# Rescheduling of Vector-engine side work (second half of x, FFN scale/zero tables, mask bias, output-weight low halves) and of the SP queue order around the table write-back

A Trainium2 kernel in raw Bass, reviewed for correctness before it was run.

## The reference

~~~python
import numpy as np
import jax
import jax.numpy as jnp
def _softmax(x, axis=-1):
    return jax.nn.softmax(x, axis=axis)
def _gelu(x):
    return jax.nn.gelu(x, approximate=True)
def _silu(x):
    return jax.nn.silu(x)
def _sigmoid(x):
    return jax.nn.sigmoid(x)
def _layernorm(x, axis=-1, eps=1e-05):
    m = jnp.mean(x, axis=axis, keepdims=True)
    v = jnp.var(x, axis=axis, keepdims=True)
    return (x - m) / jnp.sqrt(v + eps)
def _scatter_add(tgt, idx, src, axis=0):
    return tgt.at[idx].add(src)
def _segment_sum(src, seg, n):
    return jax.ops.segment_sum(src, seg, n)
kernel_name = 'mk_decoder_postln_d1_seqx_r8_b2415b'
def setup_inputs(seed: int=0):
    np.random.seed(seed)
    _w = jnp.asarray
    def _rec_inputs():
        import jax
        import jax.numpy as jnp
        _rk = jax.random.key(seed)
        x = 7.22e-05 + 1 * jax.random.normal(jax.random.fold_in(_rk, 1), (8, 128, 512), jnp.float32)
        _lenS = 128 - jax.random.randint(jax.random.fold_in(_rk, 7), (8,), 0, max(1, 128 // 4) + 1, jnp.int32)
        _lenS2 = 128 - jax.random.randint(jax.random.fold_in(_rk, 8), (8,), 0, max(1, 128 // 4) + 1, jnp.int32)
        _ctx_4096P = jax.random.normal(jax.random.fold_in(_rk, 11), (8, 16, 512), jnp.float32)
        _ctx_4096c = jax.random.dirichlet(jax.random.fold_in(_rk, 511), 0.3 * jnp.ones((16,), jnp.float32), (8, 128))
        _ctx_4096t = jnp.einsum('bsk,bkd->bsd', _ctx_4096c, _ctx_4096P)
        _ctx_4096t = _ctx_4096t * jax.lax.rsqrt(jnp.mean(jnp.square(_ctx_4096t)) + 1e-12) * 0.953939
        ctx_4096 = 4.13588e-05 + 0.999923 * (_ctx_4096t + 0.3 * jax.random.normal(jax.random.fold_in(_rk, 611), (8, 128, 512), jnp.float32))
        _validS = jnp.arange(128)[None, :] < _lenS[:, None]
        _validS2 = jnp.arange(128)[None, :] < _lenS2[:, None]
        _causal = jnp.tril(jnp.ones((128, 128), dtype=bool))
        mask_BxSxS2_ff1 = jnp.where(jnp.ones((8, 128, 128), dtype=bool), 1.0, 0.0).astype(jnp.float32)
        return (x, ctx_4096, mask_BxSxS2_ff1)
    x, ctx_4096, mask_BxSxS2_ff1 = _rec_inputs()
    def _L0_attn_setup():
        import jax, jax.numpy as jnp
        import numpy as np
        import math
        B, L, D, H = (32, 64, 512, 32)
        HD = D // H
        key = jax.random.key(seed)
        ks = jax.random.split(key, 9)
        s = 1.0 / math.sqrt(D)
        return {'x': jax.random.normal(ks[0], (B, L, D), jnp.float32), 'Wq': jax.random.normal(ks[1], (D, D), jnp.float32) * s, 'bq': jax.random.normal(ks[2], (D,), jnp.float32) * s, 'Wk': jax.random.normal(ks[3], (D, D), jnp.float32) * s, 'bk': jax.random.normal(ks[4], (D,), jnp.float32) * s, 'Wv': jax.random.normal(ks[5], (D, D), jnp.float32) * s, 'bv': jax.random.normal(ks[6], (D,), jnp.float32) * s, 'Wo': jax.random.normal(ks[7], (D, D), jnp.float32) * s, 'bo': jax.random.normal(ks[8], (D,), jnp.float32) * s}
    _L0_attn_all = _L0_attn_setup()
    _L0_attn_in = {k: v for k, v in _L0_attn_all.items() if k in ('Wq', 'bq', 'Wk', 'bk', 'Wv', 'bv', 'Wo', 'bo')}
    del _L0_attn_all
    def _L0_xattn_setup():
        import jax, jax.numpy as jnp
        import numpy as np
        N_Q_HEADS = 32
        N_KV_HEADS = 8
        D_MODEL = 512
        D_K = 128
        D_V = 128
        ROPE_BASE = 10000.0
        def _rope(x):
            d = x.shape[-1]
            s = x.shape[2]
            inv_freq = 1.0 / ROPE_BASE ** (jnp.arange(0, d, 2, dtype=jnp.float32) / d)
            ang = jnp.arange(s, dtype=jnp.float32)[:, None] * inv_freq[None, :]
            cos = jnp.concatenate([jnp.cos(ang), jnp.cos(ang)], axis=-1)[None, None]
            sin = jnp.concatenate([jnp.sin(ang), jnp.sin(ang)], axis=-1)[None, None]
            x1, x2 = (x[..., :d // 2], x[..., d // 2:])
            rot = jnp.concatenate([-x2, x1], axis=-1)
            return x * cos + rot * sin
        key = jax.random.key(seed)
        ks = jax.random.split(key, 8)
        bs, s = (2, 128)
        inp = {'query': jax.random.normal(ks[0], (bs, s, D_MODEL), dtype=jnp.float32), 'key': jax.random.normal(ks[1], (bs, s, D_MODEL), dtype=jnp.float32), 'value': jax.random.normal(ks[2], (bs, s, D_MODEL), dtype=jnp.float32), 'mask': jnp.ones((bs, s, s), dtype=jnp.float32), 'wq': jax.random.normal(ks[3], (D_MODEL, N_Q_HEADS * D_K), dtype=jnp.float32) * 0.02, 'wk': jax.random.normal(ks[4], (D_MODEL, N_KV_HEADS * D_K), dtype=jnp.float32) * 0.02, 'wv': jax.random.normal(ks[5], (D_MODEL, N_KV_HEADS * D_V), dtype=jnp.float32) * 0.02, 'wo': jax.random.normal(ks[6], (N_Q_HEADS * D_V, D_MODEL), dtype=jnp.float32) * 0.02}
        return inp
    _L0_xattn_all = _L0_xattn_setup()
    _L0_xattn_in = {k: v for k, v in _L0_xattn_all.items() if k in ('wq', 'wk', 'wv', 'wo')}
    del _L0_xattn_all
    def _L0_ffn_setup():
        import jax, jax.numpy as jnp
        import numpy as np
        HIDDEN = 512
        INTER = 1376
        GROUPSIZE = 128
        PACK = 8
        def dequant_gptq(qweight, scales, zeros, groupsize):
            K = qweight.shape[0] * PACK
            N = qweight.shape[1]
            k = jnp.arange(K)
            q = qweight[k // PACK, :] >> (k % PACK * 4)[:, None] & 15
            n = jnp.arange(N)
            z = zeros[:, n // PACK] >> (n % PACK * 4)[None, :] & 15
            s = scales.astype(jnp.float32)
            zp = (z.astype(jnp.float32) + 1.0) * s
            g = k // groupsize
            return q.astype(jnp.float32) * s[g] - zp[g]
        key = jax.random.key(seed)
        ks = jax.random.split(key, 11)
        imax = 2147483647
        G_h = HIDDEN // GROUPSIZE
        G_i = (INTER + GROUPSIZE - 1) // GROUPSIZE
        x = (jax.random.normal(ks[0], (2, 256, HIDDEN), dtype=jnp.float32) * 0.5).astype(jnp.float16)
        return {'x': x, 'gate_qweight': jax.random.randint(ks[1], (HIDDEN // PACK, INTER), 0, imax, dtype=jnp.int32), 'gate_scales': (jax.random.uniform(ks[2], (G_h, INTER), dtype=jnp.float32) * 0.01 + 0.001).astype(jnp.float16), 'gate_zeros': jax.random.randint(ks[3], (G_h, INTER // PACK), 0, imax, dtype=jnp.int32), 'up_qweight': jax.random.randint(ks[4], (HIDDEN // PACK, INTER), 0, imax, dtype=jnp.int32), 'up_scales': (jax.random.uniform(ks[5], (G_h, INTER), dtype=jnp.float32) * 0.01 + 0.001).astype(jnp.float16), 'up_zeros': jax.random.randint(ks[6], (G_h, INTER // PACK), 0, imax, dtype=jnp.int32), 'down_qweight': jax.random.randint(ks[7], (INTER // PACK, HIDDEN), 0, imax, dtype=jnp.int32), 'down_scales': (jax.random.uniform(ks[8], (G_i, HIDDEN), dtype=jnp.float32) * 0.01 + 0.001).astype(jnp.float16), 'down_zeros': jax.random.randint(ks[9], (G_i, HIDDEN // PACK), 0, imax, dtype=jnp.int32)}
    _L0_ffn_all = _L0_ffn_setup()
    _L0_ffn_in = {k: v for k, v in _L0_ffn_all.items() if k in ('gate_qweight', 'gate_scales', 'gate_zeros', 'up_qweight', 'up_scales', 'up_zeros', 'down_qweight', 'down_scales', 'down_zeros')}
    del _L0_ffn_all
    return {'x': x, 'ctx_4096': ctx_4096, 'mask_BxSxS2_ff1': mask_BxSxS2_ff1, 'L0_attn_Wq': _L0_attn_in['Wq'], 'L0_attn_bq': _L0_attn_in['bq'], 'L0_attn_Wk': _L0_attn_in['Wk'], 'L0_attn_bk': _L0_attn_in['bk'], 'L0_attn_Wv': _L0_attn_in['Wv'], 'L0_attn_bv': _L0_attn_in['bv'], 'L0_attn_Wo': _L0_attn_in['Wo'], 'L0_attn_bo': _L0_attn_in['bo'], 'L0_xattn_wq': _L0_xattn_in['wq'], 'L0_xattn_wk': _L0_xattn_in['wk'], 'L0_xattn_wv': _L0_xattn_in['wv'], 'L0_xattn_wo': _L0_xattn_in['wo'], 'L0_ffn_gate_qweight': _L0_ffn_in['gate_qweight'], 'L0_ffn_gate_scales': _L0_ffn_in['gate_scales'], 'L0_ffn_gate_zeros': _L0_ffn_in['gate_zeros'], 'L0_ffn_up_qweight': _L0_ffn_in['up_qweight'], 'L0_ffn_up_scales': _L0_ffn_in['up_scales'], 'L0_ffn_up_zeros': _L0_ffn_in['up_zeros'], 'L0_ffn_down_qweight': _L0_ffn_in['down_qweight'], 'L0_ffn_down_scales': _L0_ffn_in['down_scales'], 'L0_ffn_down_zeros': _L0_ffn_in['down_zeros']}
def reference(x, ctx_4096, mask_BxSxS2_ff1, L0_attn_Wq, L0_attn_bq, L0_attn_Wk, L0_attn_bk, L0_attn_Wv, L0_attn_bv, L0_attn_Wo, L0_attn_bo, L0_xattn_wq, L0_xattn_wk, L0_xattn_wv, L0_xattn_wo, L0_ffn_gate_qweight, L0_ffn_gate_scales, L0_ffn_gate_zeros, L0_ffn_up_qweight, L0_ffn_up_scales, L0_ffn_up_zeros, L0_ffn_down_qweight, L0_ffn_down_scales, L0_ffn_down_zeros):
    import jax
    import jax.numpy as jnp
    def _L0_attn_ref(x, Wq, bq, Wk, bk, Wv, bv, Wo, bo):
        import jax, jax.numpy as jnp
        import numpy as np
        import math
        B, L, D, H = (32, 64, 512, 32)
        HD = D // H
        b, l, d = x.shape
        h, hd = (H, HD)
        q = (x @ Wq.T + bq).reshape(b, l, h, hd).transpose(0, 2, 1, 3)
        k = (x @ Wk.T + bk).reshape(b, l, h, hd).transpose(0, 2, 1, 3)
        v = (x @ Wv.T + bv).reshape(b, l, h, hd).transpose(0, 2, 1, 3)
        scores = jnp.einsum('bhqd,bhkd->bhqk', q, k) / math.sqrt(hd)
        causal = jnp.tril(jnp.ones((l, l), bool))
        scores = jnp.where(causal, scores, -jnp.inf)
        att = jax.nn.softmax(scores, axis=-1)
        out = jnp.einsum('bhqk,bhkd->bhqd', att, v)
        out = out.transpose(0, 2, 1, 3).reshape(b, l, d)
        return out @ Wo.T + bo
    def _L0_xattn_ref(query, key, value, mask, wq, wk, wv, wo):
        import jax, jax.numpy as jnp
        import numpy as np
        N_Q_HEADS = 32
        N_KV_HEADS = 8
        D_MODEL = 512
        D_K = 128
        D_V = 128
        ROPE_BASE = 10000.0
        def _rope(x):
            d = x.shape[-1]
            s = x.shape[2]
            inv_freq = 1.0 / ROPE_BASE ** (jnp.arange(0, d, 2, dtype=jnp.float32) / d)
            ang = jnp.arange(s, dtype=jnp.float32)[:, None] * inv_freq[None, :]
            cos = jnp.concatenate([jnp.cos(ang), jnp.cos(ang)], axis=-1)[None, None]
            sin = jnp.concatenate([jnp.sin(ang), jnp.sin(ang)], axis=-1)[None, None]
            x1, x2 = (x[..., :d // 2], x[..., d // 2:])
            rot = jnp.concatenate([-x2, x1], axis=-1)
            return x * cos + rot * sin
        bs, s, _ = query.shape
        g = N_Q_HEADS // N_KV_HEADS
        q = (query @ wq).reshape(bs, s, N_Q_HEADS, D_K).transpose(0, 2, 1, 3)
        k = (key @ wk).reshape(bs, s, N_KV_HEADS, D_K).transpose(0, 2, 1, 3)
        v = (value @ wv).reshape(bs, s, N_KV_HEADS, D_V).transpose(0, 2, 1, 3)
        q = _rope(q)
        k = _rope(k)
        scale = jnp.sqrt(jnp.float32(D_K))
        qg = q.reshape(bs, N_KV_HEADS, g, s, D_K)
        scores = jnp.einsum('bhgqd,bhkd->bhgqk', qg, k) / scale
        masked = jnp.where(mask[:, None, None].astype(bool), scores, -1000000000.0)
        w = jax.nn.softmax(masked, axis=-1)
        out = jnp.einsum('bhgqk,bhkd->bhgqd', w, v)
        out = out.reshape(bs, N_Q_HEADS, s, D_V).transpose(0, 2, 1, 3).reshape(bs, s, N_Q_HEADS * D_V)
        return out @ wo
    def _L0_ffn_ref(x, gate_qweight, gate_scales, gate_zeros, up_qweight, up_scales, up_zeros, down_qweight, down_scales, down_zeros):
        import jax, jax.numpy as jnp
        import numpy as np
        HIDDEN = 512
        INTER = 1376
        GROUPSIZE = 128
        PACK = 8
        def dequant_gptq(qweight, scales, zeros, groupsize):
            K = qweight.shape[0] * PACK
            N = qweight.shape[1]
            k = jnp.arange(K)
            q = qweight[k // PACK, :] >> (k % PACK * 4)[:, None] & 15
            n = jnp.arange(N)
            z = zeros[:, n // PACK] >> (n % PACK * 4)[None, :] & 15
            s = scales.astype(jnp.float32)
            zp = (z.astype(jnp.float32) + 1.0) * s
            g = k // groupsize
            return q.astype(jnp.float32) * s[g] - zp[g]
        B, S, H = x.shape
        x2 = x.reshape(-1, H).astype(jnp.float32)
        Wg = dequant_gptq(gate_qweight, gate_scales, gate_zeros, GROUPSIZE)
        Wu = dequant_gptq(up_qweight, up_scales, up_zeros, GROUPSIZE)
        Wd = dequant_gptq(down_qweight, down_scales, down_zeros, GROUPSIZE)
        gate = x2 @ Wg
        up = x2 @ Wu
        inter = gate * jax.nn.sigmoid(gate) * up
        out = (inter @ Wd).astype(jnp.float16)
        return out.reshape(B, S, H)
    x = _layernorm(x + _L0_attn_ref(x, L0_attn_Wq, L0_attn_bq, L0_attn_Wk, L0_attn_bk, L0_attn_Wv, L0_attn_bv, L0_attn_Wo, L0_attn_bo), axis=-1)
    x = _layernorm(x + _L0_xattn_ref(x, ctx_4096, ctx_4096, mask_BxSxS2_ff1, L0_xattn_wq, L0_xattn_wk, L0_xattn_wv, L0_xattn_wo), axis=-1)
    x = _layernorm(x + _L0_ffn_ref(x, L0_ffn_gate_qweight, L0_ffn_gate_scales, L0_ffn_gate_zeros, L0_ffn_up_qweight, L0_ffn_up_scales, L0_ffn_up_zeros, L0_ffn_down_qweight, L0_ffn_down_scales, L0_ffn_down_zeros), axis=-1)
    return x
_drawn_inputs = setup_inputs
def setup_inputs(seed=0):
    import zlib
    import numpy as np
    out = dict(_drawn_inputs(seed))
    spreads = {}
    factors = {'L0_attn_bq': 5.311, 'L0_attn_bk': 8.0, 'L0_xattn_wq': 2.794, 'L0_xattn_wk': 2.798}
    for name, (base, spread) in spreads.items():
        noise = np.random.default_rng([zlib.crc32(name.encode()), seed]).standard_normal(out[name].shape)
        drawn = base * np.exp(spread * noise) if base else spread * noise
        out[name] = jnp.asarray(drawn.astype(out[name].dtype))
    for name, factor in factors.items():
        out[name] = (out[name] * factor).astype(out[name].dtype)
    return out
~~~

## The kernel before

This version passed the check below.

Parts that the change does not touch are left out, as marked.

~~~python
from contextlib import ExitStack
import numpy as np
import concourse.bass as bass
from concourse import mybir
ALU = mybir.AluOpType
ACT = mybir.ActivationFunctionType
AX_X = mybir.AxisListType.X
F32 = mybir.dt.float32
F16 = mybir.dt.float16
BF16 = mybir.dt.bfloat16
I32 = mybir.dt.int32
U16 = mybir.dt.uint16
P = 128
NB, S, D = 8, 128, 512
T = NB * S
NK = D // P
HALF = 512
NHALF = T // HALF
BH = HALF // S
H1, HD1 = 32, 16
HC = P // HD1
ROWS = 2 * HD1
G, QH, DK = 8, 4, 128
INTER, GS, PACK = 1376, 128, 8
NI = -(-INTER // P)
IPAD = NI * P
NR = 3 * NI
EPS = 1e-5
E_X = 6
E_W = 8
E_QK = 6
E_V1 = 6
E_P = 8
E_Q2 = 9
E_V2 = 7
E_I = 3
NEG = -(2.0 ** 100)
BLOCKS = NK * NHALF
TILES1 = 2 * BH
STEPS1 = BLOCKS * TILES1
FIRST = -TILES1 - 4
PAIRED = (0, 1), (G - 2, G - 1)
ORDER = ([(0, 0), (1, 0), (0, 1), (1, 1)] + [(g, h) for g in range(2, G - 2) for h in range(NHALF)]
         + [(G - 2, 0), (G - 1, 0), (G - 2, 1), (G - 1, 1)])
T0 = STEPS1 + 6
IDLE = 16
STEPS = len(ORDER) * BH
END = T0 + STEPS
def fill_plan():
    plan = [(STEPS1 - 12, "k", (0,)), (STEPS1 - 11, "o", (0,)), (STEPS1 - 10, "o", (1,)), (STEPS1 - 9, "t", (0, 0))]
    plan += [(STEPS1 - 9, "o", (2,)), (STEPS1 - 8, "t", (0, 1)), (STEPS1 - 8, "o", (3,)), (STEPS1 - 7, "t", (0, 2))]
    plan += [(STEPS1 - 7, "v", (0,)), (STEPS1 - 6, "t", (0, 3))]
    plan += [(STEPS1 - 5 + h, "q", (0, h)) for h in range(QH)]
    plan += [(STEPS1 - 1, "k", (1,)), (STEPS1, "v", (1,))]
    plan += [(STEPS1 + 1, "q", (1, 0)), (STEPS1 + 2, "q", (1, 1)), (STEPS1 + 3, "q", (1, 2)), (STEPS1 + 5, "q", (1, 3))]
    plan += [(T0, "o", (4,)), (T0, "o", (5,)), (T0 + 1, "o", (6,)), (T0 + 1, "o", (7,))]
    plan += [(T0 + 2, "t", (0, 4)), (T0 + 2, "k", (2,)), (T0 + 2, "t", (0, 5)), (T0 + 3, "t", (0, 6)), (T0 + 3, "t", (0, 7))]
    plan += [(T0 + 4, "q", (2, 0)), (T0 + 4, "q", (2, 1)), (T0 + 5, "q", (2, 2)), (T0 + 6, "q", (2, 3)), (T0 + 6, "v", (2,))]
    for block in range(3, len(ORDER)):
        s = T0 + BH * (block - 1) - 1
        plan += [(s, "q", (block, 0)), (s, "k", (block,)), (s + 1, "q", (block, 1)), (s + 2, "q", (block, 2)),
                 (s + 3, "q", (block, 3)), (s + 3 if block < len(ORDER) - 1 else s + 4, "v", (block,))]
    plan += [(END - 5, "t", (1, 0)), (END - 5, "t", (1, 1)), (END - 4, "t", (1, 2)), (END - 3, "t", (1, 3))]
    plan.sort(key=lambda fill: fill[0])
    return plan
FILLS = fill_plan()
NF = len(FILLS)
ROPES = [f for f, (_, kind, _) in enumerate(FILLS) if kind in "qk"]
BLOCK_OF = {(g, h): n for n, (g, h) in enumerate(ORDER)}
def fills_at(t):
    return [f for f, fill in enumerate(FILLS) if fill[0] == t]
def turned_first(t):
    return [f for f in fills_at(t)[:2 if t == T0 + 3 else 1] if FILLS[f][1] == "t"]
def find_fill(kind, *what):
    return FILLS.index(next(f for f in FILLS if f[1] == kind and f[2] == what))
def ropes_before(f):
    return sum(1 for r in ROPES if r < f)
def first_fill(g):
    return min(f for f, (_, kind, what) in enumerate(FILLS) if kind in "kvq" and ORDER[what[0]][0] == g)
def last_fill(g):
    return max(f for f, (_, kind, what) in enumerate(FILLS) if kind in "kvq" and ORDER[what[0]][0] == g)
def last_merge(g):
    return BH * BLOCK_OF[(g, NHALF - 1)] + BH - 1
def weight_plan():
    qkv = {0: [39, 41, 42, 43, 44, 45], 1: [54, 55, 56, 57, 58, 59]}
    out = {0: [50, 52, 60, 61], 1: [T0 + 2, T0 + 3, T0 + 4, T0 + 5]}
    for g in range(2, G):
        s, room = FILLS[last_fill(g - 2)][0] + 1, FILLS[first_fill(g)][0] - FILLS[last_fill(g - 2)][0] - 1
        qkv[g] = [s + p for p in range(6)] if room >= 6 else [s, s, s + 1, s + 1, s + 2, s + 2]
        s = T0 + last_merge(g - 2) + 4
        out[g] = [s + h for h in range(QH)]
    return qkv, out
QKV_SLOT, OUT_SLOT = weight_plan()
FIRST_SCORES = {0: -4, 1: -2}
FIRST_EXPS = {0: -3, 1: -1}
W1_SLOT = {(2, 1): 1, (2, 2): 2, (3, 0): 7, (3, 1): 9, (3, 2): 10}
X_SLOT = {0: 10, 1: 12, 2: 14, 3: 15}
CTX_SLOT = {(1, 0): 11, (1, 1): 12, (1, 2): 20, (1, 3): 21, (0, 0): 25, (0, 1): 27, (0, 2): 29, (0, 3): 31}
POOL_WO1_SLOT = {0: 35, 1: 36, 2: 37}
WO1_SLOT = {3: 43}
TABLE_SLOT, MASK_SLOT, BIAS_SLOT, SCALES_SLOT = 18, 23, 17, 26
POOL_QKV, POOL_OUT = (0, 1), (0,)
APPLY_SLOT = {(0, b): FILLS[find_fill("o", b)][0] + 1 for b in range(NB)}
APPLY_SLOT.update({(1, b): T0 + BH * (BLOCK_OF[(G - 1, b // BH)]) + b % BH + 5 for b in range(NB)})
SHIFTED = [(0, b) for b in range(BH, NB)]
LATE_TURN = {APPLY_SLOT[(1, b)] + 1: b for b in range(BH, NB)}
NSPLIT = 4
CODED = [(i, h) for i in range(NSPLIT, NI) for h in range(NHALF)]
GATE_UP = [(i, 0) for i in range(NSPLIT)] + CODED
WOVEN = [(i, 1) for i in range(NSPLIT)]
PER_WOVEN = 3
CODE_BANK = 0, 1, 6, 7, 0, 1, 2, 3
WOVEN_BANK = 4, 5
GU_POS = {ih: n for n, ih in enumerate(GATE_UP)}
FIRST_LATE = min(n for n, (_, h) in enumerate(GATE_UP) if h == 1)
def is_coded(n):
    return GATE_UP[n][0] >= NSPLIT
def coded_before(n):
    return max(0, n - NSPLIT)
def woven_at(c, step):
    j = (c - 1 - step) // PER_WOVEN
    return [j] if 0 <= j < len(WOVEN) and (c - 1 - step) % PER_WOVEN == 0 else []
DOWN_EARLY = {4: END + 1, 5: END + 2}
EARLY_GU = {END: 1, END + 2: 2, END + 4: 3}
CODES_SLOT = {0: T0 + 26, 1: T0 + 48, 2: T0 + 49, 3: T0 + 53, 4: END, 5: END + 1}
WEIGHTS_SLOT = {0: T0 + 34, 1: T0 + 50, 2: T0 + 56, 3: END}
LOAD_CODES = {0: T0 + 4, 1: T0 + 6}
LOAD_CODES.update({i + 2: slot + 1 for i, slot in CODES_SLOT.items() if slot < T0 + 60})
GU_USE = {0: END, 1: END + 1, 2: END + 4, 3: END + 5}
DOWN_CODES = (7, 8, 9, 10)
DOWN_SPLIT = tuple(i for i in range(NI) if i not in DOWN_CODES)
LAST_TILE = {b: max(v for v in range(STEPS) if ORDER[v // BH][1] * BH + v % BH == b) for b in range(NB)}
def decoder_kernel(nc, x, xT, ctxT, mask, w1, woT, cols, bo, xwq, xwk, xwv, xwo,
                   fq, fs, fz, fc, stack_d, tables_d, ident_d, tri_d, cosq_d, sinq_d, cosk_d, sink_d, shq_d, shz_d, out):
    with ExitStack() as ctx:
        def sem(name):
            return ctx.enter_context(nc.semaphore(name))
        def sb(name, shape, dt, stack=ctx):
            return stack.enter_context(nc.sbuf_tensor(name, shape, dt))
        bank = [ctx.enter_context(nc.psum_tensor(f"bank{i}", [P, 512], F32)) for i in range(8)]
        res = sb("res", [P, NB, D], F32)
        aTh = sb("aTh", [P, NK, T], F16)
        aTl = sb("aTl", [P, NK, T], F16)
        prob = sb("prob", [P, 2, 512], F32)
        pT = sb("pT", [P, 2, 2, 512], F16)
        nmax = sb("nmax", [P, 2, 4], F32)
        ebias = sb("ebias", [P, 2, 4], F32)
        ident = sb("ident", [P, P], F32)
        identb = sb("identb", [P, P], BF16)
        tri = sb("tri", [P, P], BF16)
        mbias = sb("mbias", [P, NB, S], BF16)
        bcol = sb("bcol", [P, 3 * NK + HC], F32)
        bcols = sb("bcols", [P, 3, NK], F32)
        cosq = sb("cosq", [P, S], F32)
        sinq = sb("sinq", [P, S], F32)
        cosk = sb("cosk", [P, S], F32)
        sink = sb("sink", [P, S], F32)
        shq = sb("shq", [P, 1], U16)
        shz = sb("shz", [P, PACK], I32)
        rden1 = sb("rden1", [P, 2, HC], F32)
        den2 = sb("den2", [P, 2, QH], F32)
# ... lines 162 to 310 left out
        def _(sp):
# ... lines 312 to 325 left out
            def bring_keys(j):
# ... lines 327 to 329 left out
                for slot, part in enumerate((0, 1, 0)):
                    for side in range(2):
                        rows = slice(slot * ROWS + side * HD1, slot * ROWS + (side + 1) * HD1)
                        sp.dma_start(kstk[rows, j % 2, side, :, :],
                                     stack_d[j % 2, part].rearrange("(p s d) t -> s d p t", s=2, d=HD1)[side]
                                     ).then_inc(stack_in[j % 2], 16)
            def stack_rows(j):
                keep_rows(j, 0, k1_out, 2 * j - 1)
                keep_rows(j, 2, q1_out, 2 * j)
# ... lines 339 to 363 left out
                sp.dma_start(xos[:, :, :], xwo.rearrange("(h p) n -> p h n", p=P)[:, g * QH:(g + 1) * QH, :]).then_inc(xo_in, 16)
            def turn_probabilities(v):
                sp.wait_ge(c_pn_lo, v + 1)
                if v >= 2:
                    sp.wait_ge(c_pv, v - 1)
                else:
                    sp.wait_ge(pv_done, STEPS1)
                sp.dma_start_transpose(pT[:, v % 2, :, :].rearrange("p c (h q) -> p (c h) q", q=S),
                                       pn[:, v % 2, :, :].rearrange("p c k -> p (c k)")).then_inc(c_pT_in[v % 2], 16)
            def load_codes(i):
                if i == 0:
                    sp.wait_ge(fill_free, find_fill("o", NB - 1) + 1)
                if 2 <= i < DOWN_CODES[0] + 2:
                    sp.wait_ge(f_deq, i - 1)
                if i - 2 in DOWN_CODES:
                    sp.wait_ge(f_code, i - 2 - NSPLIT + 1)
                    sp.wait_ge(f_dcode, DOWN_CODES.index(i - 2) + 1)
                sp.dma_start(qst[:, i % 2, :].rearrange("p (m n) -> p m n", m=3),
                             fq[i].rearrange("m p n -> p m n")).then_inc(codes_in[i % 2], 16)
                sp.dma_start(tst[:, i % 2, :, :],
                             tables_d[:, 3 * i:3 * i + 3, :].rearrange("t m n -> t (m n)").partition_broadcast(P)).then_inc(codes_in[i % 2], 16)
                if i in DOWN_CODES:
                    sp.wait_ge(c_wo, STEPS)
                    sp.dma_start(wds[i][:, :], tables_d[1, 3 * i + 2, :].partition_broadcast(P)).then_inc(scales_in, 16)
            def load_first_w1(c, i):
                sp.dma_start(w1s[c][:, i, :, :], w1[c, i]).then_inc(w1_first[3 * c + i], 16)
            def load_ctx(half):
                sp.dma_start(xs[half][:, :, :],
                             ctxT.rearrange("(k p) t -> p k t", p=P)[:, :, half * HALF:(half + 1) * HALF]).then_inc(ctx_in[half], 16)
            load_first_w1(0, 0)
            for k in range(0, NK, 2):
                sp.dma_start(xs[0][:, k, :], xT[k * P:(k + 1) * P, 0:HALF]).then_inc(x_in[k], 16)
            load_first_w1(0, 1)
            load_first_w1(0, 2)
            for i in range(3):
                load_first_w1(1, i)
            for dst, src in ((ident, ident_d), (tri_f, tri_d)):
                sp.dma_start(dst[:, :], src).then_inc(early_in, 16)
            keep_first_keys()
            bring_keys(0)
            load_w1(2)
            stack_rows(1)
            sp.wait_ge(xT_lo, NK)
            sp.dma_start(xs[0][:, :, :], xT.rearrange("(k p) t -> p k t", p=P)[:, :, HALF:2 * HALF]).then_inc(x_late, 16)
            load_w1(3)
            sp.wait_ge(w1_lo, 6)
            load_ctx(1)
            for dst, src in ((cosq, cosq_d), (sinq, sinq_d), (cosk, cosk_d), (sink, sink_d), (shq, shq_d), (scol16, fc)):
                sp.dma_start(dst[:, :], src).then_inc(table_in, 16)
            stack_rows(2)
            sp.dma_start(res[:, :, :], x.rearrange("b t d -> t b d")).then_inc(res_in, 16)
            sp.dma_start(bo_bc[:, :], bo.partition_broadcast(P)).then_inc(res_in, 16)
            sp.dma_start(tz[:, :], fz).then_inc(codes_tab_in, 16)
            sp.dma_start(ts[:, :], fs).then_inc(codes_tab_in, 16)
            sp.dma_start(shz[:, :], shz_d).then_inc(codes_tab_in, 16)
            sp.dma_start(mask_f[:, :, :], mask.rearrange("b q k -> q b k")).then_inc(table_in, 16)
            sp.wait_ge(xT_lo, NHALF * NK)
            load_ctx(0)
            stack_rows(3)
            sp.dma_start(woTs[:, :, :], woT.rearrange("(k p) n -> p k n", p=P)).then_inc(wo1_in, 16)
            sp.wait_ge(tab_ready, 2)
            for t, src in enumerate((z1, sw)):
                sp.dma_start(tables_d[t], src[:, :]).then_inc(tab_out, 16)
            stack_rows(4)
            stack_rows(5)
            load_q(0)
            load_kv(0)
            stack_rows(6)
            sp.wait_ge(tab_out, 32)
            load_o(0)
            load_q(1)
            stack_rows(7)
            load_kv(1)
            load_o(1)
            for t in range(STEPS1 - 8, END + 1):
                if 1 <= t - T0:
                    turn_probabilities(t - T0 - 1)
                for g in range(2, G):
                    if QKV_SLOT[g - 1][3] + 1 == t:
                        load_q(g)
                    if QKV_SLOT[g - 1][5] + 1 == t:
                        load_kv(g)
                    if OUT_SLOT[g - 1][3] + 1 == t:
                        load_o(g)
                for i, slot in LOAD_CODES.items():
                    if slot == t:
                        load_codes(i)
            for i in range(len(LOAD_CODES), NI):
                load_codes(i)
            for b in range(NB - 1):
                sp.wait_ge(ln_out, 2 * NB + b + 1)
                sp.dma_start(out[b], res[:, b, :]).then_inc(out_done, 16)
            sp.wait_ge(ln_out, 3 * NB)
            sp.dma_start(out[NB - 1, :, 0:D // 2], res[:, NB - 1, 0:D // 2]).then_inc(out_done, 16)
            sp.wait_ge(out_done, 16 * (NB + 1))
        @block.gpsimd
        def _(pool):
            nc.gpsimd.memset(pT[:, 0, 0, :], 0.0).then_inc(idle_zero, 1)
            nc.gpsimd.memset(power[:, :], -0.5).then_inc(power_set, 1)
            pool.wait_ge(power_set, 1)
            pool.wait_ge(bias_in, 16)
            for side, done in enumerate((first_hi, first_lo)):
                pool.wait_ge(done, 1)
                head_keys(nc.gpsimd, 0, side).then_inc(zk_left, 1)
            pool.wait_ge(early_in, 32)
            nc.gpsimd.tensor_copy(identb[:, :], ident[:, :]).then_inc(consts_ready, 1)
            nc.gpsimd.tensor_copy(tri[:, :], tri_f[:, :]).then_inc(consts_ready, 1)
            def split_keys(j):
                pool.wait_ge(k1_f32, j + 1)
                pool.wait_ge(k1_out, 32 * j)
                if j == 1:
                    pool.wait_ge(zk_left, 2)
                    pool.wait_ge(zk_right, 2)
                nc.gpsimd.tensor_copy(k1h[:, :], qkf[:, 0, :]).then_inc(qk_hi, 1)
                pool.wait_ge(qk_hi, 2 * j - 1)
                nc.gpsimd.tensor_tensor(k1l[:, :], qkf[:, 0, :], k1h[:, :], ALU.subtract).then_inc(qk_lo, 1)
            def split_queries(j):
                pool.wait_ge(q1_f32, j + 1)
                pool.wait_ge(q1_out, 32 * j - 16)
                if j == 1:
                    pool.wait_ge(q1_first, 16)
                    pool.wait_ge(s_psum, 2)
                nc.gpsimd.tensor_copy(q1h[:, :], qkf[:, 1, :]).then_inc(qk_hi, 1)
                pool.wait_ge(qk_hi, 2 * j)
                nc.gpsimd.tensor_tensor(q1l[:, :], qkf[:, 1, :], q1h[:, :], ALU.subtract).then_inc(qk_lo, 1)
# ... lines 489 to 619 left out
            for t in range(FIRST, END + 7):
# ... lines 621 to 626 left out
                pieces(t)
                if BIAS_SLOT <= t < BIAS_SLOT + NB:
                    add_bias(t - BIAS_SLOT)
                if 1 <= v <= STEPS and t - 1 not in CODES_SLOT.values():
                    p_lo(v - 1)
# ... lines 632 to 652 left out
                for i in CODES_SLOT:
                    if CODES_SLOT[i] == t:
                        if v < STEPS:
                            p_lo(v)
                        scale_codes(i)
                if t == SCALES_SLOT:
                    pool.wait_ge(table_in, 112)
                    nc.gpsimd.tensor_copy(scol[:, :, :, :].rearrange("p i m k -> p (i m k)"), scol16[:, :]).then_inc(scol_ready, 1)
# ... lines 661 to 686 left out
        def _(act):
# ... lines 688 to 784 left out
            def late_turned_hi(b):
                act.wait_ge(late_psum, b - BH + 1)
                split_hi(aTh[:, :, b * S:(b + 1) * S], by_k(bank[4 + b % 2][:, :]), E_X).then_inc(late_hi, 1)
            def weight_pieces(t):
                for g in range(len(POOL_QKV), G):
                    for piece in range(6):
# ... lines 791 to 835 left out
            for t in range(FIRST, T0):
# ... lines 837 to 868 left out
                if t == 2:
                    w1_split_hi(2, 0)
                for k, slot in X_SLOT.items():
                    if slot == t:
                        x_split_hi(1, k)
                weight_pieces(t)
                bank_splits([f for f in fills_at(t) if f not in turned_first(t)])
                rotations(fills_at(t - 1))
# ... lines 877 to 954 left out
            for t in range(T0, END + 7):
# ... lines 956 to 976 left out
                rotations(fills_at(t - 1)[1 if v >= 1 else 0:])
                weight_pieces(t)
                bank_splits([f for f in fills_at(t)[:1] if FILLS[f][1] == "v"])
                if 2 < v <= STEPS + 1:
# ... lines 981 to 1026 left out
        def _(dve):
# ... lines 1028 to 1087 left out
                e, r = layer * NB + b, res[:, b, :]
                dve.wait_ge(ln_rs, e + 1)
                nc.vector.tensor_scalar(r, r, lnmv[:, e % 3, 0:1], lnrs[:, e % 3, :], ALU.subtract,
                                        ALU.mult).then_inc(ln_out, 1)
            def add_self(f):
                b = FILLS[f][2][0]
                dve.wait_ge(fill_psum, f + 1)
                dve.wait_ge(res_ready, b + 1)
                nc.vector.scalar_tensor_tensor(out=res[:, b, :], in0=bank[f % 2][:, :], scalar=2.0 ** (-E_V1 - E_W),
                                               in1=res[:, b, :], op0=ALU.mult, op1=ALU.add).then_inc(fill_free, 1)
            def turned_lo(f):
                layer, b = FILLS[f][2]
                dve.wait_ge(xt_hi, sum(1 for k in FILLS[:f + 1] if k[1] == "t"))
                split_lo(aTl[:, :, b * S:(b + 1) * S], by_k(bank[f % 2][:, :]), aTh[:, :, b * S:(b + 1) * S],
                         E_X).then_inc(fill_free, 1)
            def late_turned_lo(b):
                dve.wait_ge(late_hi, b - BH + 1)
                split_lo(aTl[:, :, b * S:(b + 1) * S], by_k(bank[4 + b % 2][:, :]), aTh[:, :, b * S:(b + 1) * S],
                         E_X).then_inc(late_lo, 1)
            def by_batch(table, rows):
                return table[rows, :].unsqueeze(1).to_broadcast([rows.stop - rows.start, BH, S])
            def as_batches(tile):
                return tile.rearrange("p (b t) -> p b t", b=BH)
            def rotation_parts(f):
                r = ropes_before(f)
                cos, sin, e = (cosk, sink, E_QK) if FILLS[f][1] == "k" else (cosq, sinq, E_Q2)
                every, lo, hi = slice(0, P), slice(0, P // 2), slice(P // 2, P)
                dve.wait_ge(fill_psum, f + 1)
                if r >= 2:
                    dve.wait_ge(rope_rot, r - 1)
                for dst, src, to, table in ((rcos, every, every, cos), (rsin, hi, lo, sin), (rsin, lo, hi, sin)):
                    last = nc.vector.scalar_tensor_tensor(
                        out=as_batches(dst[to, r % 2, :]), in0=as_batches(bank[f % 2][src, :]), scalar=2.0 ** (e - E_X - E_W),
                        in1=by_batch(table, src), op0=ALU.mult, op1=ALU.mult)
                last.then_inc(fill_free, 1)
            def values_lo(f):
                n = FILLS[f][2][0]
                dve.wait_ge(v2_hi, n + 1)
                split_lo(v2l[:, n % 2, :, :], bank[f % 2][:, :].rearrange("p (b d) -> p b d", b=BH),
                         v2h[:, n % 2, :, :], E_V2 - E_X - E_W).then_inc(fill_free, 1)
            def consume(f):
                kind = FILLS[f][1]
                if kind in "kq":
                    rotation_parts(f)
                if kind == "v":
                    values_lo(f)
                if kind == "t":
                    turned_lo(f)
                if kind == "o":
                    add_self(f)
                    statistics(0, FILLS[f][2][0])
            def qkv_lo(g, piece):
                dst, src, hi = ((xql[:, g % 2, piece, :], xqs[:, piece, :], xqh[:, g % 2, piece, :]) if piece < 4 else
                                ((xkl, xvl)[piece - 4][:, g % 2, :, :], (xks, xvs)[piece - 4][:, :, :],
                                 (xkh, xvh)[piece - 4][:, g % 2, :, :]))
                dve.wait_ge(xq_hi, 6 * (g - len(POOL_QKV)) + piece + 1)
                split_lo(dst, src, hi, E_W).then_inc(xq_lo, 1)
            def o_weight_lo(g, h):
                dve.wait_ge(xo_hi, QH * (g - len(POOL_OUT)) + h + 1)
                split_lo(xol[:, g % 2, h, :], xos[:, h, :], xoh[:, g % 2, h, :], E_W).then_inc(xo_lo, 1)
            def weight_pieces(t):
                for g in range(len(POOL_QKV), G):
                    for piece in range(6):
                        if QKV_SLOT[g][piece] == t:
                            qkv_lo(g, piece)
                for g in range(len(POOL_OUT), G):
                    for h in range(QH):
                        if OUT_SLOT[g][h] == t:
                            o_weight_lo(g, h)
            def apply_norms(t):
                for (layer, b), slot in APPLY_SLOT.items():
                    if slot == t and (layer, b) not in SHIFTED:
                        normalised(layer, b)
            def row_max(v):
                dve.wait_ge(c_s, v + 1)
                if v >= 2:
                    dve.wait_ge(c_exp, v - 1)
                nc.vector.tensor_reduce(nmax[:, v % 2, :], bank[2 + v % 2][:, :].rearrange("p (h k) -> p h k", h=QH),
                                        AX_X, ALU.max, negate=True).then_inc(c_nmax, 1)
            def row_sum_inverse(v):
                dve.wait_ge(c_dens, v + 1)
                nc.vector.reciprocal(rden2[:, v % 2, :], dens[:, v % 2, :]).then_inc(c_rden, 1)
            def o_lo(v):
                dve.wait_ge(c_o_hi, v + 1)
                if v >= 2:
                    dve.wait_ge(c_wo, v - 1)
                split_lo(o2l[:, v % 2, :, :], bank[4 + v % 2][:, :].rearrange("p (h t) -> p h t", h=QH), o2h[:, v % 2, :, :],
                         -E_P).then_inc(c_o_lo, 1)
            def add_out(v):
                r = res[:, batch_of(v), :]
                dve.wait_ge(c_wo, v + 1)
                if v < BH:
                    dve.wait_ge(ln_out, batch_of(v) + 1)
                nc.vector.scalar_tensor_tensor(out=r, in0=bank[6 + v % 2][:, :], scalar=2.0 ** (-E_V2 - E_W),
                                               in1=r, op0=ALU.mult, op1=ALU.add).then_inc(c_acc, 1)
            def table_shift():
                dve.wait_ge(codes_tab_in, 48)
                nc.vector.tensor_tensor(znb[:, :].rearrange("r (w j) -> r w j", j=PACK),
                                        tz[:, :].unsqueeze(2).to_broadcast([NR, D // PACK, PACK]),
                                        shz[0:NR, :].unsqueeze(1).to_broadcast([NR, D // PACK, PACK]),
                                        ALU.logical_shift_right).then_inc(tab_step, 1)
            def table_scales():
                nc.vector.tensor_scalar(sw[:, :], ts[:, :], 2.0 ** E_W, None, ALU.mult).then_inc(tab_ready, 1)
            def table_digits():
                dve.wait_ge(tab_step, 1)
                nc.vector.tensor_scalar(znb[:, :], znb[:, :], 15, None, ALU.bitwise_and).then_inc(tab_step, 1)
            def table_zeros():
                dve.wait_ge(tab_step, 2)
                nc.vector.tensor_scalar(z1[:, :], znb[:, :], 1.0, None, ALU.add).then_inc(tab_ready, 1)
            def digits(i):
                dve.wait_ge(codes_in[i % 2], 32 * (i // 2 + 1))
                if i - 1 in DOWN_CODES:
                    dve.wait_ge(f_dcast, DOWN_CODES.index(i - 1) + 1)
                nc.vector.tensor_scalar(nib[:, :], qst[:, i % 2, :], shq[:, 0:1], 15, ALU.logical_shift_right,
                                        ALU.bitwise_and).then_inc(f_nib, 1)
            def differences(i):
                dve.wait_ge(f_nib, i + 1)
                if 2 <= i < DOWN_CODES[0] + 2:
                    dve.wait_ge(f_deq, i - 1)
                if i - 2 >= NSPLIT:
                    dve.wait_ge(f_cb, 8 * coded_before(GU_POS[(i - 2, 1)]) + 8)
                down_part, sums = slice(2 * D, 3 * D), slice(0, 3 * D)
                if i >= NSPLIT:
                    gu = slice(0, 2 * D)
                    nc.vector.tensor_tensor(dif[:, i % 2, gu], nib[:, gu], tst[:, i % 2, 0, gu], ALU.subtract).then_inc(f_code, 1)
                    sums = down_part
# ... lines 1214 to 1241 left out
                                               op0=ALU.mult, op1=ALU.mult).then_inc(f_inter, 1)
            nc.vector.memset(kstk[:, :, :, :, :], 0.0).then_inc(zeroed, 1)
            for i in range(2):
                nc.vector.memset(v1h[:, i, :, :, HD1:HD1 + 1], 1.0).then_inc(consts_ready, 1)
            def x_split_lo(half, k):
                cols = slice(half * HALF, (half + 1) * HALF)
                dve.wait_ge(xT_hi, half * NK + k + 1)
                split_lo(aTl[:, k, cols], xs[0][:, k, :], aTh[:, k, cols], E_X).then_inc(xT_lo, 1)
            def first_split_lo(i):
                dst, hi, done = ((k1l, k1h, k1_f32), (q1l, q1h, q1_f32))[i]
                dve.wait_ge(done, 1)
                dve.wait_ge(first_hi, i + 1)
                nc.vector.tensor_tensor(dst[:, :], qkf[:, i, :], hi[:, :], ALU.subtract).then_inc(first_lo, 1)
            w1_split_lo(0, 0)
            for k in range(NK):
                x_split_lo(0, k)
            w1_split_lo(0, 1)
            w1_split_lo(0, 2)
            for t in range(FIRST, T0):
                j, n = t // TILES1, t % TILES1
                if t == FIRST + 2:
                    first_split_lo(0)
                if t == FIRST + 3:
                    for i in range(3):
                        w1_split_lo(1, i)
                if t == FIRST + 4:
                    first_split_lo(1)
                if t == FIRST_SCORES[0]:
                    dve.wait_ge(bias_in, 16)
                    dve.wait_ge(first_hi, 1)
                    dve.wait_ge(first_lo, 1)
                    for side in range(2):
                        head_keys(nc.vector, 1, side).then_inc(zk_right, 1)
                for u in FIRST_SCORES:
                    if FIRST_SCORES[u] == t:
                        row_max1(u)
                if 2 <= t < STEPS1:
                    row_max1(t)
                if j + 1 < BLOCKS and n == 4 and t > -TILES1:
                    v1_split_lo(j + 1)
                for f in turned_first(t):
                    consume(f)
                if t == FIRST_EXPS[1]:
                    p1_lo(0)
                if 3 <= t <= STEPS1 + 1:
                    p1_lo(t - 2)
                if t >= 4 and t % 2 == 0 and (t - 4) // 2 < BLOCKS * BH:
                    normalise((t - 4) // 2)
                if t >= TILES1 + 5 and n == 5:
                    turned_out(j - 1)
                apply_norms(t)
                if t == 3:
                    w1_split_lo(2, 0)
                for k, slot in X_SLOT.items():
                    if slot == t - 1:
                        x_split_lo(1, k)
                for k, slot in WO1_SLOT.items():
                    if slot == t:
                        wo1_split(k)
                for step, work in enumerate((table_shift, table_digits, table_zeros, table_scales)):
                    if t == TABLE_SLOT + step:
                        work()
                if t == MASK_SLOT:
                    dve.wait_ge(table_in, 112)
                    nc.vector.tensor_scalar(mbias[:, :, :], mask_f[:, :, :], 0.0, NEG, ALU.is_equal,
                                            ALU.mult).then_inc(mask_ready, 1)
                weight_pieces(t - 1)
                for f in fills_at(t):
                    if f not in turned_first(t):
                        consume(f)
            for t in range(T0, END + 7):
                v = t - T0
                if 4 <= v < STEPS + 4:
                    add_out(v - 4)
                if v < STEPS:
                    row_max(v)
                if 4 <= v < STEPS + 4 and LAST_TILE[batch_of(v - 4)] == v - 4:
                    statistics(1, batch_of(v - 4))
                if v != 3:
                    weight_pieces(t - 1)
                apply_norms(t)
                early = [f for f in fills_at(t)[:1] if f in ROPES] + turned_first(t) + [f for f in fills_at(t) if FILLS[f][1] == "o"]
                if v == 2:
                    early += [find_fill("k", 2)]
                for f in early:
                    consume(f)
                if v == 3:
                    weight_pieces(t - 1)
                if v == 2:
                    o_lo(0)
                    early += [find_fill("t", 0, 5)]
                    consume(early[-1])
                if v < STEPS:
                    row_sum_inverse(v)
                for f in fills_at(t)[:1]:
                    if f not in early:
                        consume(f)
                if 2 < v <= STEPS + 1:
                    o_lo(v - 2)
                for f in fills_at(t)[1:]:
                    if f not in early:
                        consume(f)
                if t in LATE_TURN:
                    late_turned_lo(LATE_TURN[t])
                if t == GU_USE[0]:
                    gate_times_up(0)
                for i in CODES_SLOT:
                    if WEIGHTS_SLOT.get(i) == t:
                        weights_lo(i)
                    if CODES_SLOT[i] == t:
                        digits(i)
                        differences(i)
                for n in GU_USE:
                    if GU_USE[n] == t and n > 0:
                        gate_times_up(n)
            def finish(n):
                add_bank(n, 1, 2)
                add_bank(n, 1, 3)
                gate_times_up(n)
            def woven_times_up(j):
                dve.wait_ge(w_up, j + 1)
                dve.wait_ge(w_gated, j + 1)
                nc.vector.scalar_tensor_tensor(out=gated_w[:, :], in0=bank[WOVEN_BANK[1]][:, :], scalar=2.0 ** (E_I - E_X - E_W),
                                               in1=gated_w[:, :], op0=ALU.mult, op1=ALU.mult).then_inc(w_inter, 1)
            for n in range(len(GU_USE), len(GATE_UP)):
                i, half = GATE_UP[n]
                if n > len(GU_USE):
                    finish(n - 1)
                for j in woven_at(n - NSPLIT, 3):
                    woven_times_up(j)
                add_bank(n, 0, 2)
                add_bank(n, 0, 3)
                if half == 0 and len(CODES_SLOT) <= i + 1 < NI:
                    differences(i + 1)
                if half == 1 and len(CODES_SLOT) <= i + 2 < NI:
                    digits(i + 2)
            finish(len(GATE_UP) - 1)
            def scale_part(b, e):
                use = len(DOWN_CODES) * b + e
                dve.wait_ge(f_yc, use + 1)
                if use == 0:
                    dve.wait_ge(scales_in, 16 * len(DOWN_CODES))
                nc.vector.scalar_tensor_tensor(out=part[:, b % 2, e, :], in0=part_bank(use)[:, :], scalar=2.0 ** (-E_I - E_W),
                                               in1=wds[DOWN_CODES[e]][:, :], op0=ALU.mult, op1=ALU.mult).then_inc(f_part, 1)
            def add_ffn(b):
                dve.wait_ge(f_y, b + 1)
                dve.wait_ge(f_parts, b + 1)
                nc.vector.scalar_tensor_tensor(out=yh[:, b % 2, :], in0=bank[WOVEN_BANK[b % 2]][:, :], scalar=2.0 ** (-E_I - E_W),
                                               in1=part[:, b % 2, 0, :], op0=ALU.mult, op1=ALU.add).then_inc(f_y16, 1)
                dve.wait_ge(f_y16, b + 1)
                nc.vector.tensor_tensor(res[:, b, :], res[:, b, :], yh[:, b % 2, :], ALU.add).then_inc(ln_sum, 1)
            for b in range(2):
                for e in range(len(DOWN_CODES)):
                    scale_part(b, e)
            def add_ffn_half(b, m):
                cols = slice(m * D // 2, (m + 1) * D // 2)
                dve.wait_ge(f_y, b + 1 + m)
                if m == 0:
                    dve.wait_ge(f_parts, b + 1)
                nc.vector.scalar_tensor_tensor(out=yh[:, b % 2, cols], in0=last_bank(m)[:, cols], scalar=2.0 ** (-E_I - E_W),
# ... lines 1402 to 1791 left out
def constants():
# ... lines 1793 to 1800 left out
    return {
# ... lines 1802 to 1805 left out
        "shz": np.tile((4 * ar(PACK)).astype(np.int32)[None, :], (P, 1)),
# ... lines 1807 to 1839 left out
_ARGS = ["x", "xT", "ctxT", "mask", "w1", "woT", "cols", "bo", "xwq", "xwk", "xwv", "xwo",
         "fq", "fs", "fz", "fc", "stack", "tables", "ident", "tri", "cosq", "sinq", "cosk", "sink", "shq", "shz"]
_SCRATCH = {"stack": (2, 4, P, HALF), "tables": (2, NR, D)}
def kernel(**inputs):
# ... lines 1844 to 1848 left out
    for name in _ARGS:
        if name in _SCRATCH:
            args.append(nc.dram_tensor(name, _SCRATCH[name], F16).ap())
            continue
        arrays[f"in_{name}"] = np.ascontiguousarray(data[name])
        args.append(nc.dram_tensor(f"in_{name}", arrays[f"in_{name}"].shape,
                                   mybir.dt.from_np(arrays[f"in_{name}"].dtype), kind="ExternalInput").ap())
    out = nc.dram_tensor("out", (NB, S, D), F32, kind="ExternalOutput").ap()
# ... lines 1857 to 1859 left out
~~~

## The change

The change spreads the Vector engine's preparatory work over lighter steps of the first attention. The last two low splits of the second half of x come earlier, the four table steps go to 22, 23, 30 and 31, and the mask bias goes to 38. SP issues the key and query stacking of blocks 4 and 5 before it waits for the tables, so the later tables do not hold up scores. In the second attention the output-weight low splits move behind `o_lo(v - 2)`, so the merged heads reach the output projection sooner.

~~~diff
--- before.py
+++ after.py
@@ -93,13 +93,14 @@
 QKV_SLOT, OUT_SLOT = weight_plan()
 FIRST_SCORES = {0: -4, 1: -2}
 FIRST_EXPS = {0: -3, 1: -1}
 W1_SLOT = {(2, 1): 1, (2, 2): 2, (3, 0): 7, (3, 1): 9, (3, 2): 10}
-X_SLOT = {0: 10, 1: 12, 2: 14, 3: 15}
+X_SLOT = {0: 10, 1: 12, 2: 13, 3: 13}
 CTX_SLOT = {(1, 0): 11, (1, 1): 12, (1, 2): 20, (1, 3): 21, (0, 0): 25, (0, 1): 27, (0, 2): 29, (0, 3): 31}
 POOL_WO1_SLOT = {0: 35, 1: 36, 2: 37}
 WO1_SLOT = {3: 43}
-TABLE_SLOT, MASK_SLOT, BIAS_SLOT, SCALES_SLOT = 18, 23, 17, 26
+TABLE_SLOTS = 22, 23, 30, 31
+MASK_SLOT, BIAS_SLOT, SCALES_SLOT = 38, 17, 26
 POOL_QKV, POOL_OUT = (0, 1), (0,)
 APPLY_SLOT = {(0, b): FILLS[find_fill("o", b)][0] + 1 for b in range(NB)}
 APPLY_SLOT.update({(1, b): T0 + BH * (BLOCK_OF[(G - 1, b // BH)]) + b % BH + 5 for b in range(NB)})
 SHIFTED = [(0, b) for b in range(BH, NB)]
@@ -420,13 +421,13 @@
             sp.wait_ge(xT_lo, NHALF * NK)
             load_ctx(0)
             stack_rows(3)
             sp.dma_start(woTs[:, :, :], woT.rearrange("(k p) n -> p k n", p=P)).then_inc(wo1_in, 16)
+            stack_rows(4)
+            stack_rows(5)
             sp.wait_ge(tab_ready, 2)
             for t, src in enumerate((z1, sw)):
                 sp.dma_start(tables_d[t], src[:, :]).then_inc(tab_out, 16)
-            stack_rows(4)
-            stack_rows(5)
             load_q(0)
             load_kv(0)
             stack_rows(6)
             sp.wait_ge(tab_out, 32)
@@ -1144,13 +1145,14 @@
                 split_lo(dst, src, hi, E_W).then_inc(xq_lo, 1)
             def o_weight_lo(g, h):
                 dve.wait_ge(xo_hi, QH * (g - len(POOL_OUT)) + h + 1)
                 split_lo(xol[:, g % 2, h, :], xos[:, h, :], xoh[:, g % 2, h, :], E_W).then_inc(xo_lo, 1)
-            def weight_pieces(t):
+            def qkv_pieces(t):
                 for g in range(len(POOL_QKV), G):
                     for piece in range(6):
                         if QKV_SLOT[g][piece] == t:
                             qkv_lo(g, piece)
+            def o_pieces(t):
                 for g in range(len(POOL_OUT), G):
                     for h in range(QH):
                         if OUT_SLOT[g][h] == t:
                             o_weight_lo(g, h)
@@ -1298,15 +1300,16 @@
                 for k, slot in WO1_SLOT.items():
                     if slot == t:
                         wo1_split(k)
                 for step, work in enumerate((table_shift, table_digits, table_zeros, table_scales)):
-                    if t == TABLE_SLOT + step:
+                    if t == TABLE_SLOTS[step]:
                         work()
                 if t == MASK_SLOT:
                     dve.wait_ge(table_in, 112)
                     nc.vector.tensor_scalar(mbias[:, :, :], mask_f[:, :, :], 0.0, NEG, ALU.is_equal,
                                             ALU.mult).then_inc(mask_ready, 1)
-                weight_pieces(t - 1)
+                qkv_pieces(t - 1)
+                o_pieces(t - 1)
                 for f in fills_at(t):
                     if f not in turned_first(t):
                         consume(f)
             for t in range(T0, END + 7):
@@ -1317,17 +1320,18 @@
                     row_max(v)
                 if 4 <= v < STEPS + 4 and LAST_TILE[batch_of(v - 4)] == v - 4:
                     statistics(1, batch_of(v - 4))
                 if v != 3:
-                    weight_pieces(t - 1)
+                    qkv_pieces(t - 1)
                 apply_norms(t)
                 early = [f for f in fills_at(t)[:1] if f in ROPES] + turned_first(t) + [f for f in fills_at(t) if FILLS[f][1] == "o"]
                 if v == 2:
                     early += [find_fill("k", 2)]
                 for f in early:
                     consume(f)
                 if v == 3:
-                    weight_pieces(t - 1)
+                    qkv_pieces(t - 1)
+                    o_pieces(t - 1)
                 if v == 2:
                     o_lo(0)
                     early += [find_fill("t", 0, 5)]
                     consume(early[-1])
@@ -1337,8 +1341,10 @@
                     if f not in early:
                         consume(f)
                 if 2 < v <= STEPS + 1:
                     o_lo(v - 2)
+                if v != 3:
+                    o_pieces(t - 1)
                 for f in fills_at(t)[1:]:
                     if f not in early:
                         consume(f)
                 if t in LATE_TURN:
~~~

## The check

The check is the build for the chip, then a run in the instruction-level simulator with its race detector on. The run must end, and the outputs must be finite and agree with the reference within bounds. The ways it can end:

A. it passes
B. a data race: two accesses to the same memory (SBUF, PSUM or DRAM) that nothing orders, a PSUM bank conflict among them
C. a semaphore race: a wait that different increments can meet, or an increment or clear that is not ordered with a wait and can change what the wait sees
D. deadlock or hang: instructions wait on each other for ever, whether the build finds the cycle, the simulator stops, or the run times out
E. NaN or inf turns up in an output or on the way
F. wrong values: finite, but they differ from the reference by more than the check allows
G. a read of memory that was never written or still holds another tile's data, or an access out of bounds
H. the build refuses the kernel: no space, an operand or instruction that the hardware rules do not allow, or a check of the builder such as low-precision accumulation
I. the chip stops the program with an error

## The review, before the run

Constants: STEPS1 = 64, T0 = 70, STEPS = 64, END = 134. There are eight blocks of eight steps in the first attention.

**x split.** ACT runs `x_split_hi(1, k)` when `slot == t`, and DVE runs the low part when `slot == t - 1`. k = 2 and 3 now share ACT step 13 and DVE step 14. Dict order keeps 2 before 3 on both engines, so `dve.wait_ge(xT_hi, half * NK + k + 1)` waits for 7 and then 8 in the order produced. Slot 10 already waited for the `x_late` load, so no new wait is introduced. `load_ctx(0)` still waits for `xT_lo` at 8 before it overwrites `xs[0]`. Safe.

**Tables.** The order is still shift, digits, zeros, scales. `tab_step` goes 1, 2 and `tab_ready` goes 1, 2, with the same waits. `codes_tab_in` at 48 covers the three loads (`tz`, `ts`, `shz`) issued after `stack_rows(2)`, well before step 22. No arithmetic changes.

**SP order.** `stack_rows(4)` and `stack_rows(5)` need nothing from the tables. Left behind `tab_ready`, block 4's stack would have waited for DVE step 31, just before its scores at step 32. The new order avoids that and creates no cycle. `tables_d` is read only by `load_codes`, first at T0+4, after SP passed `sp.wait_ge(tab_out, 32)`. That wait also still precedes `load_o(0)`, should `xos` reuse the table tiles.

**Mask.** `mask_f` is now read at step 38 instead of 23. `table_in` at 112 is seven loads, all issued earlier. `mbias` is needed by the second attention, from step 62, behind `mask_ready`. The risk is storage reuse, since `sb` takes a stack and much of this kernel's SBUF must be shared. `load_q(0)` and `load_kv(0)` follow `stack_rows(5)`, about steps 34 to 37, because pool splits group 0 from step 39. If `xqs`, `xks` or `xvs` lay over `mask_f`, the old step 23 was ordered by the stack chain, and step 38 would not be. `load_o(0)`, after `stack_rows(6)` at about step 42, would probably still be ordered through row maxima past step 38. The allocations are not shown, so this point remains open.

**Split weight pieces.** All three DVE calls of `weight_pieces` are replaced; ACT has its own function of that name. Groups 0 and 1 of QKV and group 0 of O belong to pool, so both new calls do nothing in the first loop. At v = 3 both pieces stay in their old place. At every other v each runs exactly once, so `xq_lo` and `xo_lo` totals hold. `xol[g % 2]` is still written only after `xo_hi`.

**Possible cycle.** For group 2, `last_merge(0)` = 11 gives slots T0+15 to T0+18, so DVE makes the last piece at v = 19, now after `o_lo(17)`. The first user is tile 16, whose sum `add_out(16)` takes at v = 20. Group 7 is equally tight: pieces at v = 52 to 55, first tile 52, summed at v = 56. If PE issued the output product of tile 16 before the value product of tile 17, DVE and PE would wait on each other.

DVE's order is `o_lo(17)`, the remaining fills, `add_out(16)`, `row_max(20)`. That fits a PE order in which the value product of 17 precedes the output product of 16, so the move should cost at most a short stall. Group 1 has a step more and groups 3 to 6 about four.

SP's `load_o(g)` comes after `turn_probabilities` of the same step, and `o_lo(v - 2)` needs a transpose issued a step earlier. That closes no loop.

**PSUM and numerics.** No bank assignment, scale or dtype changes. `o_lo` still waits for `c_o_hi` and `c_wo`.

The place that deserves least trust is `mask_f` read at step 38 against the weight loads SP issues near step 36. The v = 19 and v = 55 output weights come next.

A 0.59, B 0.18, C 0.02, D 0.13, E 0.01, F 0.02, G 0.02, H 0.02, I 0.01

Forecast: A

## The result

The version deadlocked.

~~~text
DeadlockException: Deadlock detected!
simulate(): machine quiescent with 5 timeline(s) still parked — deadlock:
  core 0 I-10845: parked on SemWait { wait: SyncWait { sync_type: semaphore, id: 187, ant_name: Some("xo_lo"), wait_mode: sem_ge_imm, wait_value: Some(12), wait_reg: None }, receive_overhead_ns: 12 }
  core 0 I-1124: parked on SemWait { wait: SyncWait { sync_type: semaphore, id: 189, ant_name: Some("fill_free"), wait_mode: sem_ge_imm, wait_value: Some(54), wait_reg: None }, receive_overhead_ns: 8 }
  core 0 I-3237: parked on SemWait { wait: SyncWait { sync_type: semaphore, id: 183, ant_name: Some("xo_in"), wait_mode: sem_ge_imm, wait_value: Some(64), wait_reg: None }, receive_overhead_ns: 4 }
  core 0 I-336: parked on SemWait { wait: SyncWait { sync_type: semaphore, id: 187, ant_name: Some("xo_lo"), wait_mode: sem_ge_imm, wait_value: Some(12), wait_reg: None }, receive_overhead_ns: 0 }
  core 0 I-5766: parked on SemWait { wait: SyncWait { sync_type: semaphore, id: 207, ant_name: Some("c_o_hi"), wait_mode: sem_ge_imm, wait_value: Some(18), wait_reg: None }, receive_overhead_ns: 11 }
  Core 0: SP waits for DVE, DVE waits for ACT, ACT waits for SP.
  Core 0: SP is stuck at I-336 (DMACopy, kernel.py:365): xo_lo (Sem187) is 11 and must be >= 12. DVE I-5769 (TensorScalarPtr, kernel.py:1030) would add 1, but comes 2 instructions after I-5766, where DVE is stuck; 20 more instructions would add to it.
  Core 0: DVE is stuck at I-5766 (EventSemaphore, just before kernel.py:1030): c_o_hi (Sem207) is 17 and must be >= 18. ACT I-3241 (Activation, kernel.py:690) would add 1, but comes 3 instructions after I-3237, where ACT is stuck; 46 more instructions would add to it.
  Core 0: ACT is stuck at I-3237 (EventSemaphore, just before kernel.py:690): xo_in (Sem183) is 48 and must be >= 64. SP I-336 (DMACopy, kernel.py:365) would add 16, but SP is stuck at it; 4 more instructions would add to it.
  Core 0: PL is stuck at I-1124 (EventSemaphore, just before kernel.py:552): fill_free (Sem189) is 53 and must be >= 54. DVE I-5774 (TensorScalarPtr, kernel.py:1120) would add 1, but comes 6 instructions after I-5766, where DVE is stuck; 62 more instructions would add to it.
  Core 0: PE is stuck at I-10845 (EventSemaphore, just before kernel.py:283): xo_lo (Sem187) is 11 and must be >= 12. DVE I-5769 (TensorScalarPtr, kernel.py:1030) would add 1, but comes 2 instructions after I-5766, where DVE is stuck; 20 more instructions would add to it.
~~~

## The repair

A later version passed the same check. Against the failing version:

~~~diff
--- before.py
+++ after.py
@@ -1324,32 +1324,30 @@
                     qkv_pieces(t - 1)
                 apply_norms(t)
                 early = [f for f in fills_at(t)[:1] if f in ROPES] + turned_first(t) + [f for f in fills_at(t) if FILLS[f][1] == "o"]
                 if v == 2:
                     early += [find_fill("k", 2)]
                 for f in early:
                     consume(f)
                 if v == 3:
                     qkv_pieces(t - 1)
-                    o_pieces(t - 1)
+                o_pieces(t - 1)
                 if v == 2:
                     o_lo(0)
                     early += [find_fill("t", 0, 5)]
                     consume(early[-1])
                 if v < STEPS:
                     row_sum_inverse(v)
                 for f in fills_at(t)[:1]:
                     if f not in early:
                         consume(f)
                 if 2 < v <= STEPS + 1:
                     o_lo(v - 2)
-                if v != 3:
-                    o_pieces(t - 1)
                 for f in fills_at(t)[1:]:
                     if f not in early:
                         consume(f)
                 if t in LATE_TURN:
                     late_turned_lo(LATE_TURN[t])
                 if t == GU_USE[0]:
                     gate_times_up(0)
                 for i in CODES_SLOT:
                     if WEIGHTS_SLOT.get(i) == t:
~~~

## Which parts matter

Each of these was run through the same check:

- only the part of the repair at lines 1333 to 1333 (from `o_pieces(t - 1)`) of the failing version: failed with a data race ("RaceCondition: Single-core race (core 0) / WRITE(xol) without proper synchronization with prior op WRITE(xol) which is DVE instruction #333, but this WRITE is only synchronized with DVE instructions through #329. / Prior Instruction I-5472 : DVE TensorScalarPtr wait:S[xo_hi]>=2 out=[dt.float16@xol_set+2560:[[4096, 128], [1, 512]]] in=[dt.float32@xos_set+512:[[2048, 128], [1, 512]], 256, dt.float16@xoh_set+2560:[[4096, 128], [1, 512]]] op0=AluOpType.mult reverse0=False op1=AluOpType.subtract reverse1=False apply_transpose=False is_tensor_scalar_addr=False")
- only the part of the repair at lines 1345 to 1346 (from `if v != 3:`) of the failing version: deadlocked, as before

## Why

The fault is the new place of the output-weight low splits on the Vector engine. At every `v` but 3, `o_pieces(t - 1)` now stands after `o_lo(v - 2)`. Before the change, `weight_pieces(t - 1)` ran it ahead of `o_lo`.

The slots come from `s = T0 + last_merge(g - 2) + 4`. For group 2, `last_merge(0)` = 11, so `OUT_SLOT[2]` is T0+15 to T0+18. For group 3, `last_merge(1)` = 15, so `OUT_SLOT[3]` starts at T0+19. DVE runs its half one step after the slot, so group 2's fourth piece falls at v = 19.

Three things therefore meet at step T0+19:

- SP: `OUT_SLOT[g - 1][3] + 1 == t` gives `load_o(3)`. It refills `xos`, which has one copy only, and waits until group 2's low halves are done. The tool shows `xo_lo` at 11, needing 12.
- ACT: group 3's first high piece waits for that load. `xo_in` is 48 (three loads) and must be 64 (the fourth). In the printed loop, `weight_pieces(t)` stands before the block guarded by `2 < v <= STEPS + 1`, and the tool puts ACT's next `c_o_hi` increment 3 instructions after its wait.
- DVE: `o_lo(17)` waits for `c_o_hi` at 18, which is 17. Behind it stands group 2's fourth piece, the instruction that would make `xo_lo` 12.

In code order, DVE holds the missing `xo_lo` behind its wait on ACT. ACT holds the missing `c_o_hi` behind its wait on SP. SP holds the load behind its wait on DVE. The tool names the same three. PE also waits for `xo_lo` at 12, and the Pool engine waits for a DVE increment; both are held up by the cycle and are not part of the one named.

Group 1 survived because group 2 starts ten slots after group 1's last. Groups 4 to 7 each start five slots after the group before ends. Only group 3 starts one slot after group 2's last, which places its ACT wait in the very step of the reload.

The repair moves one call. Its line 1333 makes `o_pieces(t - 1)` unconditional and ahead of `row_sum_inverse` and `o_lo(v - 2)`; lines 1345 to 1346 remove the late call. At v = 19 the piece then waits only for `xo_hi`, which ACT raised at its step T0+18. `xo_lo` reaches 12, SP loads, ACT goes on and `o_lo(17)` is met. The circular order is gone, so this is a cure.

Neither part does it alone. With line 1333 only, every piece at v other than 3 is traced twice. The race reported is on `xol`, and its prior write waits for `xo_hi` at 2, which is group 1, h = 1. That write is in the failing version once, so the race comes from the half repair.

With the late call removed only, `o_pieces` runs in the second loop at v = 3 alone, so most low halves are never made. That run deadlocked too. Its message is not printed, but by the code the cause is missing increments and not this cycle.

`X_SLOT`, `TABLE_SLOTS`, `MASK_SLOT` and the SP order of `stack_rows(4)` and `stack_rows(5)` are left by the repair as they are in the failing version, and the repaired version passes; none of them is in the cycle.

The evidence does not settle whether PE and DVE would also have blocked each other at v = 19, since PE's order is left out. Moving the pieces back to the old position before `apply_norms`, with the rest of the change kept, is not among the runs shown.

## On a chip

It would hang a chip as well, because each engine holds the increment that another needs behind its own unmet wait, and no timing frees them. The Trainium skill's "Debugging Trainium Hangs" lists an unsatisfiable set of semaphore waits as a usual cause of a kernel hang, with a timeout as the symptom; this kernel was not shown on a chip.

## The review in hindsight

The review stopped at the right step, v = 19, but with the wrong partner. It treated PE as the reader of the moved halves that could block and concluded "so the move should cost at most a short stall". It then dismissed SP: "SP's `load_o(g)` comes after `turn_probabilities` of the same step, and `o_lo(v - 2)` needs a transpose issued a step earlier. That closes no loop."

That checked only the transpose. It did not ask who waits for the load itself. The exact waits of `load_o` and of ACT's output pieces are left out, but the printed lines pointed at them. `load_o` writes `xos[:, :, :]` with no second copy, and `o_weight_lo` reads it, so a reload must follow the low splits. `xo_in` is raised there for whoever splits the high halves, and DVE waits for `xo_hi`.

The review had group 2's slots, T0+15 to T0+18. Working out group 3's first slot, T0+19, would have put reload, ACT piece and last low piece in one step. `weight_pieces(t)` stands before the `2 < v` block in ACT's loop. Its slack figures for other groups measured the distance to PE's use, not to the next reload.

It gave the least trust to `mask_f`, whose read the repaired version, which passes, leaves at step 38. Deadlock got 0.13.

## What to carry to other kernels

When work that releases a buffer moves later on one engine, list everything that waits for the release, the refill of a single-copy staging buffer included, and not only the consumer of the result. Then follow each waiter onward: who needs the refill, and what stands behind that wait in its in-order stream. Compute the slots for every adjacent pair of groups, because here only the pair with no gap between them closed the cycle. When a call is moved, the removal and the insertion belong together: either half alone failed.
